# A change to a kernel

A Trainium2 kernel in raw Bass. Each change is traced through the code before it is run; then its result is given, and at the end why.

## The inputs

From the reference program:

~~~python
kernel_name = 'mk_macaron_d1_jaxref_r8_591c04'
~~~

The reference program's inputs, by name, type and shape:

~~~text
L0_attn_x: float32 [4, 512, 128]
L0_attn_Wa: float32 [128, 16]
L0_attn_ba: float32 [16]
L0_attn_We: float32 [128, 16]
L0_attn_be: float32 [16]
L0_attn_Wi: float32 [128, 128]
L0_attn_Wo: float32 [128, 128]
L0_attn_Wv: float32 [128, 128]
L0_attn_Wout: float32 [128, 128]
L0_attn_chi: float32 [16]
L0_attn_beta_p: float32 [16]
L0_attn_iv_p: float32 [16]
L0_attn_ov_p: float32 [16]
L0_ffn_gate_w: float32 [128, 8]
L0_ffn_Wg: float32 [8, 128, 256]
L0_ffn_Wu: float32 [8, 128, 256]
L0_ffn_Wd: float32 [8, 256, 128]
~~~

## The kernel

This version passes the check below. Parts that the changes do not touch are left out, as marked.

~~~python
import math
from contextlib import ExitStack
import concourse.bass as bass
from concourse import mybir
P = 128
F32 = mybir.dt.float32
F32R = mybir.dt.float32r
F16 = mybir.dt.float16
U32 = mybir.dt.uint32
I32 = mybir.dt.int32
ALU = mybir.AluOpType
ACT = mybir.ActivationFunctionType
AX = mybir.AxisListType
LOWEST = -3.0e38
LN_EPS = 1e-5
SUM_EPS = 1e-8
class Steps:
    def __init__(self, eng, sem, turn=0, per=0):
        self.eng, self.sem, self.before, self.n, self.per = eng, sem, turn * per, 0, per
    def did(self, ins):
        self.n += 1
        ins.then_inc(self.sem, 1)
    def settle(self):
        self.eng.wait_ge(self.sem, self.before + self.n)
    def end_turn(self):
        assert self.n == self.per, (self.n, self.per)
def macaron_block(nc, x_in, Wa, ba, We, be, Wi, Wo, Wv, Wout, chi, beta_p, iv_p, ov_p, gate_w, Wg, Wu, Wd, out):
    B, S, D = x_in.shape
    H = Wa.shape[1]
    DH = D // H
    E, _, I = Wg.shape
    K = max(1, int(S / E * 2))
    C = S // P
    T = B * C
    BE = B * E
    MI = I // P
    G = 4
    HG = H // G
    PAIRS = HG // 2
    VW = 32
    SCORE_SCALE = 1.0 / math.sqrt(DH)
    assert D == P and K == P and S == 512 and DH == 8 and H == 16 and MI == 2 and E == 8 and BE == 32
    with ExitStack() as ctx:
        def sb(name, shape, dt=F32):
            return ctx.enter_context(nc.sbuf_tensor(name, shape, dt))
        def sem(name):
            return ctx.enter_context(nc.semaphore(name))
# ... lines 48 to 56 left out
        bias_row = sb("bias_row", [P, D + 2 * H])
# ... lines 58 to 97 left out
        k_stack = sb("k_stack", [P, G, HG, S], F32R)
        v_ext = sb("v_ext", [P, G, C, HG, VW])
        neg_max = sb("neg_max", [P, G, C, HG])
        max_rows = sb("max_rows", [HG, 2, S], F32R)
        probs = sb("probs", [P, 8, 2, S])
        pick = probs[:].rearrange("p k c s -> p (k c s)").bitcast(F16).rearrange("p (b c e s) -> p b c e s", b=B, c=C, e=E)
        heads_out = sb("heads_out", [P, 2, S])
# ... lines 105 to 119 left out
        parts_dram = nc.dram_tensor("parts_dram", [2, B, H, 4 * DH, S], F32, kind="Internal").ap()
        zero_rows_dram = nc.dram_tensor("zero_rows_dram", [PAIRS, S], F32, kind="Internal").ap()
        ps = ctx.enter_context(nc.psum_tensor("ps", [P, 8, 512], F32))
        consts_made = sem("consts_made")
        pool_consts = sem("pool_consts")
        x_loaded = [sem(f"x_loaded{b}") for b in range(B)]
        gate_loaded = sem("gate_loaded")
        attn_weights_loaded = sem("attn_weights_loaded")
        zero_rows_stored = sem("zero_rows_stored")
        out_stored = sem("out_stored")
        def by(n, name):
            return [sem(f"{name}{i}") for i in range(n)]
# ... lines 132 to 154 left out
        stacks_loaded, max_rows_loaded = by(G, "stacks_loaded"), by(G, "max_rows_loaded")
# ... lines 156 to 160 left out
        probs_used = sem("probs_used")
        values_ready = sem("values_ready")
        heads_copied = sem("heads_copied")
        heads_turned = sem("heads_turned")
        dve_heads = sem("dve_heads")
        heads_normed = sem("heads_normed")
# ... lines 167 to 171 left out
            (heads_turned, 2), (heads_normed, 1)]
        MAX_UNITS = HG * C
        EXP_UNITS = HG * 2
        MAX_AFTER = (1, 2, 2, 2, 2, 2, 2, 3)
        block = ctx.enter_context(nc.Block())
        @block.sync
        def _(sp):
            for b in range(B):
                sp.dma_start(x[:, b * C:(b + 1) * C, :], x_in[b].rearrange("(c p) d -> p c d", p=P)).then_inc(x_loaded[b], 16)
            sp.dma_start(gate_sb[:], gate_w).then_inc(gate_loaded, 16)
            def load_expert(l, e, u):
                sp.dma_start(wg_sb[:, u:u + 1, :], Wg.rearrange("e d i -> d e i")[:, bass.ds(e, 1), :]).then_inc(expert_loaded[l][u], 16)
                sp.dma_start(wu_sb[:, u:u + 1, :], Wu.rearrange("e d i -> d e i")[:, bass.ds(e, 1), :]).then_inc(expert_loaded[l][u], 16)
                sp.dma_start(wd_sb[:, u:u + 1], Wd.rearrange("e (m p) d -> p e m d", p=P)[:, bass.ds(e, 1)]).then_inc(expert_loaded[l][u], 16)
# ... lines 186 to 192 left out
            for n, param in enumerate((beta_p, iv_p, ov_p, chi)):
                each_row = param.rearrange("(h r a) -> h r a", r=1, a=1).broadcast_to([H, DH, 1])
                sp.dma_start(head_params[:, n:n + 1], each_row).then_inc(attn_weights_loaded, 16)
            def load_experts(l):
                with sp.Fori(1, E // 2) as i:
                    for u in range(2):
                        sp.wait_ge(down_done[l], 2 * i + (u - 1))
                        load_expert(l, 2 * i + u, u)
            load_experts(0)
            sp.wait_ge(consts_made, 10)
            sp.dma_start(zero_rows_dram, zeros[0:PAIRS].bitcast(F32).rearrange("p (a t) -> p a t", a=1).broadcast_to([PAIRS, 2, S // 2])).then_inc(zero_rows_stored, 16)
            for b in range(B):
                for qk in range(2):
                    sp.wait_ge(qk_hi_ready, 2 * b + qk + 1)
                    for part in ((0, 1), (0, 2))[qk]:
                        sp.dma_start(parts_dram[qk, b, :, part * DH:(part + 1) * DH], part_hi[:, b % 2, qk, :].bitcast(F32)).then_inc(hi_stored[b % 2][qk], 16)
                    sp.wait_ge(qk_lo_ready, 2 * b + qk + 1)
                    for part in ((2, 3), (1, 3))[qk]:
                        sp.dma_start(parts_dram[qk, b, :, part * DH:(part + 1) * DH], part_lo[:, b % 2, qk, :].bitcast(F32)).then_inc(lo_stored[b % 2][qk], 16)
            def load_stacks(b, g):
                for qk in range(2):
                    rows = parts_dram[qk].rearrange("b (g pp jj) r t -> g jj b r pp t", g=G, pp=PAIRS)
                    for jj in range(2):
                        at = slice(64 * jj, 64 * jj + 4 * DH)
                        stack = q_stack[at, g] if qk == 0 else k_stack[at, g].rearrange("r (pp jj) t -> r jj pp t", jj=2)[:, jj]
                        sp.dma_start(stack.bitcast(F32), rows[g, jj, bass.ds(b, 1)].squeeze(0)).then_inc(stacks_loaded[g], 16)
                for jj in range(2):
                    sp.dma_start(q_stack[64 * jj + 4 * DH:64 * jj + 4 * DH + 1, g].bitcast(F32), zero_rows_dram).then_inc(stacks_loaded[g], 16)
            def load_max_rows(n, g):
                sp.wait_ge(max_rows_ready, n + 1)
                for jj in range(2):
                    sp.dma_start(q_stack[64 * jj + 32:64 * jj + 33, g].bitcast(F32),
                                 max_rows[2 * jj:2 * jj + 2, g % 2, :].bitcast(F32)).then_inc(max_rows_loaded[g], 16)
            for qk in range(2):
                for u in range(2):
                    sp.wait_ge(hi_stored[u][qk], 32 * B // 2)
                    sp.wait_ge(lo_stored[u][qk], 32 * B // 2)
            sp.wait_ge(zero_rows_stored, 16)
            for g in range(3):
                load_stacks(0, g)
            load_max_rows(0, 0)
            def group_loads(b, g, stacks, rows):
                n = b * G + g
                if stacks:
                    sp.wait_ge(scores_ready, n * EXP_UNITS + 1)
                    load_stacks(b if g == 0 else b + 1, (g + 3) % G)
                if rows:
                    load_max_rows(n + 1, (g + 1) % G)
            with sp.Fori(0, B - 1) as b:
                for g in range(G):
                    group_loads(b, g, True, True)
            for g in range(G):
                group_loads(B - 1, g, g == 0, g < G - 1)
            sp.wait_ge(down_done[0], E)
            load_expert(1, 0, 0)
            load_expert(1, 1, 1)
            load_experts(1)
            for b in range(B):
                sp.wait_ge(x_added[1], b + 1)
                sp.dma_start(out[b].rearrange("(c p) d -> p c d", p=P), x[:, b * C:(b + 1) * C, :]).then_inc(out_stored, 16)
            sp.wait_ge(out_stored, 16 * B)
        @block.gpsimd
        def _(pool):
            for counter, start in head_starts:
                pool.sem_inc(counter, start)
            nc.gpsimd.memset(ident[:], 0.0).then_inc(pool_consts, 1)
            nc.gpsimd.memset(row_select[:], 0.0).then_inc(pool_consts, 1)
            nc.gpsimd.memset(v_ext[:], 0.0).then_inc(pool_consts, 1)
            pool.wait_ge(pool_consts, 3)
            nc.gpsimd.affine_select(out=ident[:], in_=ident[:], compare_op=ALU.not_equal, fill=1.0, base=0,
                                    pattern=[[-1, P]], channel_multiplier=1).then_inc(consts_made, 1)
            nc.gpsimd.affine_select(out=row_select[:], in_=row_select[:], compare_op=ALU.not_equal, fill=1.0, base=0,
                                    pattern=[[-1, BE], [0, P]], channel_multiplier=1).then_inc(consts_made, 1)
            nc.gpsimd.iota(token_of_partition[:], pattern=[[P, C]], base=0, channel_multiplier=1,
                           allow_small_or_imprecise_dtypes=True).then_inc(consts_made, 1)
            nc.gpsimd.iota(token_row[:], pattern=[[1, S]], base=0, channel_multiplier=0,
                           allow_small_or_imprecise_dtypes=True).then_inc(consts_made, 1)
            nc.gpsimd.iota(row_i[:, 0:1], pattern=[[0, 1]], base=0, channel_multiplier=1).then_inc(consts_made, 1)
            nc.gpsimd.memset(zeros[:], 0.0).then_inc(consts_made, 1)
            nc.gpsimd.memset(bias_row[:, 0:D], 0.0).then_inc(consts_made, 1)
            pool.wait_ge(consts_made, 7)
            nc.gpsimd.memset(k_stack[:].bitcast(F32), 0.0).then_inc(pool_consts, 1)
            pool.wait_ge(pool_consts, 4)
            for jj in range(2):
                ones_rows = k_stack[64 * jj + 4 * DH:64 * jj + 4 * DH + 1].rearrange("r g (pp jj) t -> r g jj pp t", jj=2)[:, :, jj]
                nc.gpsimd.memset(ones_rows.bitcast(F32), 1.0).then_inc(consts_made, 1)
                pool.wait_ge(consts_made, 8 + jj)
            nc.gpsimd.memset(v_ext[:, :, :, :, DH + 1:DH + 2], 1.0).then_inc(consts_made, 1)
            def halves(l):
                for b in range(B):
                    t = slice(b * C, (b + 1) * C)
                    pool.wait_ge(xn_ready[2 * l], C * (b + 1))
                    nc.gpsimd.tensor_copy(xn_hi[:, t], xn[:, t]).then_inc(pool_halves[l], 1)
                    pool.wait_ge(pool_halves[l], b + 1)
                    nc.gpsimd.tensor_tensor(xn_lo[:, t], xn[:, t], xn_hi[:, t], ALU.subtract).then_inc(halves_ready[l], 1)
            halves(0)
            pool.wait_ge(gates_ready, 2)
            def extend_values(b):
                for g in range(G):
                    if not isinstance(b, int):
                        pool.wait_ge(probs_used, b * (2 * G) + (2 * (g - G) + 4))
                    heads = slice(g * HG, (g + 1) * HG)
                    ex = expression[:, bass.ds(b * C, C), heads].unsqueeze(3)
                    v = vae[:, bass.ds(b * C, C), g * HG * DH:(g + 1) * HG * DH].rearrange("p c (j d) -> p c j d", d=DH)
                    nc.gpsimd.tensor_tensor(v_ext[:, g, :, :, 0:DH], v, ex.broadcast_to([P, C, HG, DH]), ALU.mult).then_inc(values_ready, 1)
                    nc.gpsimd.tensor_copy(v_ext[:, g, :, :, DH:DH + 1], ex).then_inc(values_ready, 1)
            extend_values(0)
            with pool.Fori(1, B) as b:
                extend_values(b)
            halves(1)
        @block.scalar
        def _(act):
            def roots(n):
                for b in range(B):
                    t = slice(b * C, (b + 1) * C)
                    act.wait_ge(var_ready[n], b + 1)
                    nc.scalar.activation(std[:, t], mean_var[:, t, 1], ACT.Sqrt).then_inc(std_ready[n], 1)
            def copy_xnT(n, b):
                act.wait_ge(xn_turned[n], b + 1)
                nc.scalar.copy(xnT[:, b, :], ps[:, b, :]).then_inc(xnT_ready[n], 1)
# ... lines 313 to 318 left out
            def route(l):
                roots(2 * l)
                for b in range(B):
                    copy_xnT(2 * l, b)
                act.wait_ge(shifted_ready[l], 1)
                nc.scalar.activation(expo[:], shifted[:], ACT.Exp).then_inc(exp_ready[l], 1)
                if l == 0:
                    rotation()
                act.wait_ge(topk_turned[l], 1)
                nc.scalar.copy(gateT[:].rearrange("p b e -> p (b e)"), ps[:, 6, 0:BE]).then_inc(topkT_ready[l], 1)
                nc.scalar.copy(indexT[:].rearrange("p b e -> p (b e)"), ps[:, 6, BE:2 * BE]).then_inc(topkT_ready[l], 1)
                for b in range(B):
                    act.wait_ge(index_spread[l], b + 1)
                    banks = slice(2 * (b % 2), 2 * (b % 2) + 2)
                    nc.scalar.copy(index_all[:, b * E:(b + 1) * E, :].rearrange("p e s -> p (e s)"),
                                   ps[:, banks, :].rearrange("p a s -> p (a s)")).then_inc(index_all_ready[l], 1)
                for n in range(2 * B):
                    b, first = n // 2, 4 * (n % 2)
                    act.wait_ge(gathered[l], n + 1)
                    nc.scalar.copy(picked[:, first:first + 4, b, :],
                                   ps[:, 4 + n % 4, :].rearrange("p (e s) -> p e s", e=4)).then_inc(picked_ready[l], 1)
            def experts(l):
                with act.Fori(0, E // 2) as i:
                    for u in range(2):
                        for m in range(MI):
                            act.wait_ge(gate_up_done[l], i * (4 * MI) + (2 * MI * u + 2 * m + 1))
                            act.wait_ge(hidden_ready[l], i * (2 * MI) + (MI * u + m + 1))
                            nc.scalar.activation(silu[:, m, :], ps[:, 4 + 2 * m, :], ACT.Silu).then_inc(silu_ready[l], 1)
                for b in range(B):
                    act.wait_ge(scattered[l], b + 1)
                    nc.scalar.mul(moeT[:, b, :], ps[:, b, :], 0.5).then_inc(moeT_ready[l], 1)
# ... lines 350 to 352 left out
            for b in range(B):
                copy_xnT(1, b)
                for qk in range(2):
                    act.wait_ge(qk_projected, 2 * b + qk + 1)
                    if b >= 2:
                        act.wait_ge(hi_stored[b % 2][qk], 32 * (b // 2))
                    nc.scalar.copy(part_hi[:, b % 2, qk, :], ps[:, 4 + qk, :]).then_inc(qk_hi_ready, 1)
            act.wait_ge(vae_ready, T // 2)
            nc.scalar.activation(gate_exp, vae[:, :, D:], ACT.Exp, scale=-1.0).then_inc(gate_exp_ready, 1)
            def copy_max_rows(n, slot):
                act.wait_ge(max_turned, n + 1)
                nc.scalar.copy(max_rows[:, slot, :], ps[0:HG, 7, :]).then_inc(max_rows_ready, 1)
            copy_max_rows(0, 0)
            def attend(b, g, has_next):
                n = b * G + g
                for k in range(EXP_UNITS):
                    banks = slice(2 + 2 * (k % 2), 4 + 2 * (k % 2))
                    act.wait_ge(scores_ready, n * EXP_UNITS + (k + 2))
                    act.wait_ge(probs_used, n * 2 + (k // 4 + 1))
                    nc.scalar.activation(probs[:, k].rearrange("p c s -> p (c s)"), ps[:, banks, :].rearrange("p c s -> p (c s)"),
                                         ACT.Exp, scale=SCORE_SCALE).then_inc(probs_ready, 1)
                    if k == 1 and has_next:
                        copy_max_rows(n + 1, (g + 1) % 2)
                act.wait_ge(probs_used, n * 2 + 4)
                act.wait_ge(heads_turned, n + 1)
                nc.scalar.copy(heads_out[:, g % 2, :], ps[:, 6, :]).then_inc(heads_copied, 1)
            with act.Fori(0, B - 1) as b:
                for g in range(G):
                    attend(b, g, True)
            for g in range(G):
                attend(B - 1, g, g < G - 1)
            for b in range(B):
                act.wait_ge(combined_turned, b + 1)
                nc.scalar.copy(combinedT[:, b, :], ps[:, b, :]).then_inc(combinedT_ready, 1)
            route(1)
            experts(1)
        @block.vector
        def _(dve):
            def norm_stats(n, b, steps):
                tiles = range(b * C, (b + 1) * C)
                for t in tiles:
                    steps.did(nc.vector.bn_stats(out=stats[:, t, :], in_=x[:, t, :]))
                steps.settle()
                for t in tiles:
                    steps.did(nc.vector.bn_aggr(out=mean_var[:, t, :], in_=stats[:, t, :]))
                steps.settle()
                v = mean_var[:, b * C:(b + 1) * C, 1]
                nc.vector.tensor_scalar(v, v, LN_EPS, None, ALU.add).then_inc(var_ready[n], 1)
            def norm_apply(n, b, steps):
                t0 = slice(b * C, (b + 1) * C)
                dve.wait_ge(std_ready[n], b + 1)
                steps.did(nc.vector.reciprocal(rstd[:, t0], std[:, t0]))
                steps.settle()
                for t in range(b * C, (b + 1) * C):
                    nc.vector.tensor_scalar(xn[:, t, :], x[:, t, :], mean_var[:, t, 0:1], rstd[:, t:t + 1],
                                            ALU.subtract, ALU.mult).then_inc(xn_ready[n], 1)
            def rotation_angles(steps):
                dve.wait_ge(consts_made, 10)
                swapped = swap_rows[:].rearrange("p (h s q) -> p h s q", s=2, q=DH // 2)
                straight = ident[:].rearrange("p (h s q) -> p h s q", s=2, q=DH // 2)
                for s in range(2):
                    nc.vector.tensor_copy(swapped[:, :, s], straight[:, :, 1 - s]).then_inc(swap_ready, 1)
                steps.did(nc.vector.tensor_scalar(row_i[:, 1:2], row_i[:, 0:1], 4, None, ALU.bitwise_and))
                dve.wait_ge(act_rot, 2)
                steps.did(nc.vector.tensor_scalar(hp[:, 0:3], hp[:, 0:3], 1.0, None, ALU.add))
                steps.settle()
                steps.did(nc.vector.tensor_scalar(hp[:, 15:16], row_i[:, 1:2], -0.5, 1.0, ALU.mult, ALU.add))
                steps.did(nc.vector.reciprocal(hp[:, 4:7], hp[:, 0:3]))
                steps.settle()
                steps.did(nc.vector.tensor_scalar(hp[:, 8:9], hp[:, 4:5], -math.pi, math.pi / 2, ALU.mult, ALU.add))
                steps.settle()
                steps.did(nc.vector.scalar_tensor_tensor(out=hp[:, 7:8], in0=hp[:, 8:9], scalar=-1.0, in1=hp[:, 8:9],
                                                         op0=ALU.mult, op1=ALU.min))
                steps.settle()
                nc.vector.tensor_scalar(hp[:, 9:10], hp[:, 7:8], math.pi / 2, None, ALU.add).then_inc(rot_ready, 1)
# ... lines 428 to 442 left out
            def route(l, norm_steps):
                for b in range(B):
                    norm_apply(2 * l, b, norm_steps)
                steps = Steps(dve, dve_route[l])
                logits = ps[:, 4, 0:T * E].rearrange("p (t e) -> p t e", e=E)
                sh, ex, af = (a[:].rearrange("p c b e -> p (c b) e") for a in (shifted, expo, affinity))
                dve.wait_ge(logits_ready[l], 1)
                steps.did(nc.vector.tensor_reduce(top[:], logits, AX.X, ALU.max))
                steps.settle()
                nc.vector.tensor_tensor(sh, logits, top[:].unsqueeze(2).broadcast_to([P, T, E]), ALU.subtract).then_inc(shifted_ready[l], 1)
                dve.wait_ge(exp_ready[l], 1)
                steps.did(nc.vector.tensor_reduce(total[:], ex, AX.X, ALU.add))
                steps.settle()
                steps.did(nc.vector.reciprocal(rtotal[:], total[:]))
                steps.settle()
                nc.vector.tensor_tensor(af, ex, rtotal[:].unsqueeze(2).broadcast_to([P, T, E]), ALU.mult).then_inc(affinity_ready[l], 1)
                if l == 0:
                    rot_steps = Steps(dve, dve_rot)
                    rotation_angles(rot_steps)
                dve.wait_ge(affinity_turned[l], 1)
                steps.did(nc.vector.tensor_copy(work[:, 0, :], ps[0:BE, 5, :]))
                steps.settle()
                for r in range(K // 8):
                    now, then, eight = work[:, r % 2, :], work[:, (r + 1) % 2, :], slice(8 * r, 8 * r + 8)
                    steps.did(nc.vector.max(out=values[:, eight], in_=now))
                    steps.settle()
                    steps.did(nc.vector.match_replace(out=then, in_to_replace=values[:, eight], in_values=now, imm_value=LOWEST))
                    replaced = steps.n
                    steps.did(nc.vector.max_index(out=index_u[:, eight], in_max=values[:, eight], in_values=now))
                    dve.wait_ge(steps.sem, replaced)
                steps.settle()
                nc.vector.tensor_copy(index_f[:], index_u[:]).then_inc(topk_ready[l], 1)
                nc.vector.tensor_copy(index_h[:], index_u[:]).then_inc(topk_ready[l], 1)
                if l == 0:
                    rotation_rows(rot_steps)
                for b in range(B):
                    dve.wait_ge(index_all_ready[l], b + 1)
                    for c in range(C):
                        nc.vector.tensor_scalar(pick[:, b, c], index_all[:, b * E:(b + 1) * E, :], token_of_partition[:, c:c + 1],
                                                None, ALU.is_equal).then_inc(pick_ready[l], 1)
            def experts(l):
                dve.wait_ge(topkT_ready[l], 2)
                with dve.Fori(0, E // 2) as i:
                    for u in range(2):
                        e = 2 * i + u
                        dve.wait_ge(scatter_done[l], 2 * i + (u + 1))
                        for b in range(B):
                            nc.vector.tensor_scalar(place[:, u, b, :], token_row[:], indexT[:, b, bass.ds(e, 1)], None,
                                                    ALU.is_equal).then_inc(scatter_ready[l], 1)
                        for m in range(MI):
                            dve.wait_ge(silu_ready[l], i * (2 * MI) + (MI * u + m + 1))
                            dve.wait_ge(gate_up_done[l], i * (4 * MI) + (2 * MI * u + 2 * m + 2))
                            nc.vector.tensor_tensor(hidden[:, u, m, :], silu[:, m, :], ps[:, 5 - m, :], ALU.mult).then_inc(hidden_ready[l], 1)
                        dve.wait_ge(down_done[l], 2 * i + (u + 1))
                        nc.vector.tensor_tensor(weighted[:], ps[:, 7, :].rearrange("p (b d) -> p b d", b=B),
                                                gateT[:, :, bass.ds(e, 1)].broadcast_to([P, B, D]), ALU.mult).then_inc(weighted_ready[l], 1)
                        dve.wait_ge(weighted_ready[l], 2 * i + (u + 2))
                        nc.vector.tensor_copy(wy_hi[:, u], weighted[:]).then_inc(scatter_ready[l], 1)
                        dve.wait_ge(scatter_ready[l], i * (2 * (B + 2)) + ((B + 2) * u + B + 1))
                        nc.vector.tensor_tensor(wy_lo[:, u], weighted[:], wy_hi[:, u].bitcast(F32), ALU.subtract).then_inc(scatter_ready[l], 1)
            def add_moe(l, b):
                dve.wait_ge(moe_turned[l], b + 1)
                xs = x[:, b * C:(b + 1) * C, :].rearrange("p c d -> p (c d)")
                nc.vector.tensor_tensor(xs, xs, ps[:, 4 + b, :], ALU.add).then_inc(x_added[l], 1)
# ... lines 507 to 516 left out
                norm_stats(1, b, steps)
            for b in range(B):
                norm_apply(1, b, steps)
            for b in range(B):
                for qk in range(2):
                    dve.wait_ge(qk_hi_ready, 2 * b + qk + 1)
                    if b >= 2:
# ... lines 524 to 534 left out
            nc.vector.reciprocal(expression[:], gate_one[:, :, H:]).then_inc(gates_ready, 1)
            nc.vector.tensor_scalar(z_weight[:], gate_one[:, :, 0:H], SUM_EPS, None, ALU.mult).then_inc(gates_ready, 1)
            dve.wait_ge(gates_ready, 2)
            def take_max(n, g, u):
                col, qt = u // C, u % C
                dve.wait_ge(max_scores_ready, n * MAX_UNITS + (u + 1))
                nc.vector.tensor_reduce(neg_max[:, g, qt, col:col + 1], ps[:, u % 2, :], AX.X, ALU.max, negate=True).then_inc(max_taken, 1)
            def norm_heads(b, g, steps):
                n = b * G + g
                dve.wait_ge(heads_turned, n + 3)
                o = ps[:, 7, :].rearrange("p (c j w) -> p c j w", c=C, j=HG)
                zw = z_weight[:, bass.ds(b * C, C), g * HG:(g + 1) * HG]
                steps.did(nc.vector.tensor_tensor(den_a[:], o[:, :, :, DH + 1], zw, ALU.mult))
                steps.settle()
                steps.did(nc.vector.tensor_tensor(den_b[:], o[:, :, :, DH], den_a[:], ALU.add))
                steps.settle()
                steps.did(nc.vector.reciprocal(den_r[:], den_b[:]))
                steps.settle()
                dst = combined[:, bass.ds(b * C, C), g * HG * DH:(g + 1) * HG * DH].rearrange("p c (j d) -> p c j d", j=HG)
                nc.vector.tensor_tensor(dst, o[:, :, :, 0:DH], den_r[:].unsqueeze(3).broadcast_to([P, C, HG, DH]),
                                        ALU.mult).then_inc(heads_normed, 1)
            for g in range(2):
                for u in range(MAX_UNITS):
                    take_max(g, g, u)
            def attend(b, last):
                steps = Steps(dve, dve_heads, b, 3 * G)
                for g in range(G):
                    n = b * G + g
                    for u in range(MAX_UNITS):
                        if not last or g < 2:
                            take_max(n + 2, (g + 2) % G, u)
                        if u == 9 and g > 0:
                            norm_heads(b, g - 1, steps)
                norm_heads(b, G - 1, steps)
                steps.end_turn()
            with dve.Fori(0, B - 1) as b:
                attend(b, False)
            attend(B - 1, True)
            steps = Steps(dve, dve_norm[2])
            for b in range(B):
                dve.wait_ge(attention_out, b + 1)
# ... lines 576 to 584 left out
        def _(pe):
            def chunk(c):
                return slice(c * P, (c + 1) * P)
            def turn_xn(n, b):
                for c in range(C):
                    pe.wait_ge(xn_ready[n], C * b + c + 1)
                    last = nc.tensor.transpose(ps[:, b, chunk(c)], xn[:, C * b + c, :], ident[:])
                last.then_inc(xn_turned[n], 1)
            def route(l):
                for b in range(B):
                    turn_xn(2 * l, b)
                pe.wait_ge(gate_loaded, 16)
                for b in range(B):
                    pe.wait_ge(xnT_ready[2 * l], b + 1)
                    for c in range(C):
                        col = (c * B + b) * E
                        last = nc.tensor.matmul(ps[:, 4, col:col + E], xnT[:, b, chunk(c)], gate_sb[:], start=True, stop=True)
                last.then_inc(logits_ready[l], 1)
                pe.wait_ge(affinity_ready[l], 1)
                for c in range(C):
                    last = nc.tensor.transpose(ps[0:BE, 5, chunk(c)], affinity[:, c].rearrange("p b e -> p (b e)"), ident[:])
                last.then_inc(affinity_turned[l], 1)
                if l == 0:
                    pe.wait_ge(swap_ready, 2)
                    pe.wait_ge(attn_weights_loaded, 16 * 12)
                    nc.tensor.matmul(ps[:, 7, 0:D], swap_rows[:], wout_sb[:], start=True, stop=True).then_inc(wout_swapped, 1)
                pe.wait_ge(topk_ready[l], 2)
                nc.tensor.transpose(ps[:, 6, 0:BE], values[:], ident[0:BE, 0:BE])
                nc.tensor.transpose(ps[:, 6, BE:2 * BE], index_f[:], ident[0:BE, 0:BE]).then_inc(topk_turned[l], 1)
                for b in range(B):
                    if b >= 2:
                        pe.wait_ge(index_all_ready[l], b - 1)
                    for e in range(E):
                        last = nc.tensor.matmul(ps[:, 2 * (b % 2) + e // 4, chunk(e % 4)], row_select[:, b * E + e, :], index_h[:],
                                                start=True, stop=True)
                    last.then_inc(index_spread[l], 1)
                pe.wait_ge(topkT_ready[l], 2)
                if l == 0:
                    pe.wait_ge(rot_ready, 2)
                for b in range(B):
                    pe.wait_ge(pick_ready[l], C * (b + 1))
                    pe.wait_ge(halves_ready[l], b + 1)
                    for hf in range(2):
                        n = 2 * b + hf
                        if n >= 4:
                            pe.wait_ge(picked_ready[l], n - 3)
                        for c in range(C):
                            for half in (xn_hi, xn_lo):
                                last = nc.tensor.matmul(ps[:, 4 + n % 4, :], half[:, C * b + c, :], pick[:, b, c, 4 * hf:4 * hf + 4, :],
                                                        start=(c == 0 and half is xn_hi), stop=(c == C - 1 and half is xn_lo))
                        last.then_inc(gathered[l], 1)
# ... lines 636 to 683 left out
                    for c in range(C):
                        last = nc.tensor.transpose(ps[:, 4 + b, chunk(c)], moeT[:, b, chunk(c)], ident[:])
                    last.then_inc(moe_turned[l], 1)
            pe.wait_ge(consts_made, 10)
            route(0)
            experts(0)
            for b in range(B):
# ... lines 691 to 707 left out
            def max_scores(n, g, u):
                col, qt = u // C, u % C
                jj, pp = col // 2, col % 2
                pe.wait_ge(max_taken, n * MAX_UNITS + (u + 1))
                nc.tensor.matmul(ps[:, u % 2, :], q_stack[:, g, pp, chunk(qt)], k_stack[:, g, 2 * pp + jj, :],
                                 start=True, stop=True).then_inc(max_scores_ready, 1)
            def turn_max(n, g, normed):
                pe.wait_ge(max_taken, n * MAX_UNITS + (MAX_UNITS + 2))
                pe.wait_ge(heads_normed, normed + 1)
                for qt in range(C):
                    last = nc.tensor.transpose(ps[0:HG, 7, chunk(qt)], neg_max[:, g, qt, :], ident[:])
                last.then_inc(max_turned, 1)
            def scores(n, g, k):
                cp, j = k // 4, k % 4
                pe.wait_ge(probs_ready, n * EXP_UNITS + (k + 1))
                for cc in range(2):
                    last = nc.tensor.matmul(ps[:, 2 + 2 * (k % 2) + cc, :], k_stack[:, g, j, chunk(2 * cp + cc)], q_stack[:, g, j // 2, :],
                                            start=True, stop=True)
                last.then_inc(scores_ready, 1)
                return last
            def products(n, g, cp):
                pe.wait_ge(probs_ready, n * EXP_UNITS + (4 * cp + 4 + 2))
                if cp == 0:
                    pe.wait_ge(values_ready, 2 * n + 2)
                    pe.wait_ge(heads_copied, n + 1)
                for cc in range(2):
                    for j in range(HG):
                        last = nc.tensor.matmul(ps[32 * j:32 * j + 32, 6, :], v_ext[:, g, 2 * cp + cc, j, :], probs[:, 4 * cp + j, cc, :],
                                                start=(cp == 0 and cc == 0), stop=(cp == 1 and cc == 1))
                last.then_inc(probs_used, 1)
            def turn_heads(n, g, rows):
                pe.wait_ge(heads_copied, n + 2)
                pe.wait_ge(max_rows_ready, rows)
                pe.wait_ge(heads_normed, n + 1)
                for qt in range(C):
                    last = nc.tensor.transpose(ps[:, 7, chunk(qt)], heads_out[:, g % 2, chunk(qt)], ident[:])
                last.then_inc(heads_turned, 1)
            def attend(b, last):
                for g in range(G):
                    n = b * G + g
                    pe.wait_ge(max_rows_loaded[g], b * 32 + 32)
                    has_max = not last or g < 2
                    if has_max:
                        pe.wait_ge(stacks_loaded[(g + 2) % G], (b if g < 2 else b + 1) * 96 + 96)
                    u = 0
                    for k in range(EXP_UNITS):
                        scores(n, g, k)
                        if k == 0 and not (last and g == G - 1):
                            turn_max(n + 1, (g + 1) % G, b * G + max(g - 1, 0))
                        if k == 4 and g > 0:
                            turn_heads(n - 1, g - 1, n + (1 if last and g == G - 1 else 2))
                        if k == 5:
                            products(n, g, 0)
                        for _ in range(MAX_AFTER[k] if has_max else 0):
                            max_scores(n + 2, (g + 2) % G, u)
                            u += 1
                    products(n, g, 1)
                turn_heads(b * G + (G - 1), G - 1, b * G + (G if last else G + 1))
            for n in range(2):
                pe.wait_ge(stacks_loaded[n], 96)
                for u in range(MAX_UNITS):
                    max_scores(n, n, u)
                if n == 0:
                    turn_max(0, 0, 0)
            with pe.Fori(0, B - 1) as b:
                attend(b, False)
            attend(B - 1, True)
            pe.wait_ge(heads_normed, B * G + 1)
            for b in range(B):
                for c in range(C):
# ... lines 778 to 786 left out
_INS = ["L0_attn_x", "L0_attn_Wa", "L0_attn_ba", "L0_attn_We", "L0_attn_be", "L0_attn_Wi", "L0_attn_Wo", "L0_attn_Wv",
        "L0_attn_Wout", "L0_attn_chi", "L0_attn_beta_p", "L0_attn_iv_p", "L0_attn_ov_p", "L0_ffn_gate_w", "L0_ffn_Wg",
        "L0_ffn_Wu", "L0_ffn_Wd"]
_OUTS = [((4, 512, 128), "float32")]
def kernel(**inputs):
# ... lines 792 to 797 left out
    for name in _INS:
        a = _np.ascontiguousarray(inputs[name])
        arrays[f"in_{name}_dram"] = a
        args.append(nc.dram_tensor(f"in_{name}_dram", a.shape, _mybir.dt.from_np(a.dtype), kind="ExternalInput").ap())
    for i, (shape, dtype) in enumerate(_OUTS):
        dt = _mybir.dt.from_np(_np.dtype(dtype))
        args.append(nc.dram_tensor(f"out_{i}_dram", shape, dt, kind="ExternalOutput").ap())
# ... lines 805 to 809 left out
~~~

## The check

Each version is built for the chip and then run in the instruction-level simulator with its race detector on. The run must end, and the outputs must be finite and agree with the reference within bounds. A version can fail by a data race, a semaphore race, a deadlock, NaN or inf, wrong values, a read of memory that it has not written, or a refusal by the build. The simulator fills memory that was never written with NaN and refuses most reads of bytes that still belong to an earlier tile. The race detector takes semaphore waits and drains, with what follows from them, as order. Queue order serves between TensorE's matmuls and transposes, except in the row-tile case below; on another engine it does not order a compute instruction's write after an earlier compute instruction's read, whatever the distance. It also counts as data races, when nothing orders them, two engines on one PSUM bank and 32-partition quadrant, reads included; two matmuls from different row tiles of one tiling mode into one bank and quadrant; and two Pool instructions in which different Q7 cores both read or both write the same 16 partitions, the cores being counted from each operand's start partition. A wait on an engine's compute instruction covers its earlier compute instructions. Most reads of SBUF or PSUM bytes last written under another tensor's name are refused, padding included.

## Change 1, to the kernel above

~~~diff
--- before.py
+++ after.py
@@ -122,6 +122,8 @@
         ps = ctx.enter_context(nc.psum_tensor("ps", [P, 8, 512], F32))
         consts_made = sem("consts_made")
         pool_consts = sem("pool_consts")
+        ident_made = sem("ident_made")
+        attention_consts = sem("attention_consts")
         x_loaded = [sem(f"x_loaded{b}") for b in range(B)]
         gate_loaded = sem("gate_loaded")
         attn_weights_loaded = sem("attn_weights_loaded")
@@ -172,7 +174,8 @@
             (heads_turned, 2), (heads_normed, 1)]
         MAX_UNITS = HG * C
         EXP_UNITS = HG * 2
-        MAX_AFTER = (1, 2, 2, 2, 2, 2, 2, 3)
+        MAX_AFTER = (2, 2, 2, 2, 2, 2, 2, 2)
+        NORM_AT = 11
         block = ctx.enter_context(nc.Block())
         @block.sync
         def _(sp):
@@ -199,7 +202,7 @@
                         sp.wait_ge(down_done[l], 2 * i + (u - 1))
                         load_expert(l, 2 * i + u, u)
             load_experts(0)
-            sp.wait_ge(consts_made, 10)
+            sp.wait_ge(consts_made, 5)
             sp.dma_start(zero_rows_dram, zeros[0:PAIRS].bitcast(F32).rearrange("p (a t) -> p a t", a=1).broadcast_to([PAIRS, 2, S // 2])).then_inc(zero_rows_stored, 16)
             for b in range(B):
                 for qk in range(2):
@@ -228,21 +231,20 @@
                     sp.wait_ge(hi_stored[u][qk], 32 * B // 2)
                     sp.wait_ge(lo_stored[u][qk], 32 * B // 2)
             sp.wait_ge(zero_rows_stored, 16)
+            sp.wait_ge(attention_consts, 3)
             for g in range(3):
                 load_stacks(0, g)
             load_max_rows(0, 0)
-            def group_loads(b, g, stacks, rows):
-                n = b * G + g
-                if stacks:
+            load_stacks(0, 3)
+            load_max_rows(1, 1)
+            with sp.Fori(0, B - 1) as b:
+                for step in range(1, G + 1):
+                    n = b * G + step
                     sp.wait_ge(scores_ready, n * EXP_UNITS + 1)
-                    load_stacks(b if g == 0 else b + 1, (g + 3) % G)
-                if rows:
-                    load_max_rows(n + 1, (g + 1) % G)
-            with sp.Fori(0, B - 1) as b:
-                for g in range(G):
-                    group_loads(b, g, True, True)
-            for g in range(G):
-                group_loads(B - 1, g, g == 0, g < G - 1)
+                    load_stacks(b + 1, (step + 3) % G)
+                    load_max_rows(n + 1, (step + 1) % G)
+            for step in range(1, G - 1):
+                load_max_rows((B - 1) * G + step + 1, step + 1)
             sp.wait_ge(down_done[0], E)
             load_expert(1, 0, 0)
             load_expert(1, 1, 1)
@@ -257,10 +259,10 @@
                 pool.sem_inc(counter, start)
             nc.gpsimd.memset(ident[:], 0.0).then_inc(pool_consts, 1)
             nc.gpsimd.memset(row_select[:], 0.0).then_inc(pool_consts, 1)
-            nc.gpsimd.memset(v_ext[:], 0.0).then_inc(pool_consts, 1)
-            pool.wait_ge(pool_consts, 3)
+            pool.wait_ge(pool_consts, 1)
             nc.gpsimd.affine_select(out=ident[:], in_=ident[:], compare_op=ALU.not_equal, fill=1.0, base=0,
-                                    pattern=[[-1, P]], channel_multiplier=1).then_inc(consts_made, 1)
+                                    pattern=[[-1, P]], channel_multiplier=1).then_inc(ident_made, 1)
+            pool.wait_ge(pool_consts, 2)
             nc.gpsimd.affine_select(out=row_select[:], in_=row_select[:], compare_op=ALU.not_equal, fill=1.0, base=0,
                                     pattern=[[-1, BE], [0, P]], channel_multiplier=1).then_inc(consts_made, 1)
             nc.gpsimd.iota(token_of_partition[:], pattern=[[P, C]], base=0, channel_multiplier=1,
@@ -269,15 +271,16 @@
                            allow_small_or_imprecise_dtypes=True).then_inc(consts_made, 1)
             nc.gpsimd.iota(row_i[:, 0:1], pattern=[[0, 1]], base=0, channel_multiplier=1).then_inc(consts_made, 1)
             nc.gpsimd.memset(zeros[:], 0.0).then_inc(consts_made, 1)
-            nc.gpsimd.memset(bias_row[:, 0:D], 0.0).then_inc(consts_made, 1)
-            pool.wait_ge(consts_made, 7)
-            nc.gpsimd.memset(k_stack[:].bitcast(F32), 0.0).then_inc(pool_consts, 1)
-            pool.wait_ge(pool_consts, 4)
-            for jj in range(2):
-                ones_rows = k_stack[64 * jj + 4 * DH:64 * jj + 4 * DH + 1].rearrange("r g (pp jj) t -> r g jj pp t", jj=2)[:, :, jj]
-                nc.gpsimd.memset(ones_rows.bitcast(F32), 1.0).then_inc(consts_made, 1)
-                pool.wait_ge(consts_made, 8 + jj)
-            nc.gpsimd.memset(v_ext[:, :, :, :, DH + 1:DH + 2], 1.0).then_inc(consts_made, 1)
+            def attention_constants():
+                nc.gpsimd.memset(bias_row[:, 0:D], 0.0).then_inc(pool_consts, 1)
+                nc.gpsimd.memset(v_ext[:], 0.0).then_inc(pool_consts, 1)
+                nc.gpsimd.memset(k_stack[:].bitcast(F32), 0.0).then_inc(pool_consts, 1)
+                pool.wait_ge(pool_consts, 5)
+                nc.gpsimd.memset(v_ext[:, :, :, :, DH + 1:DH + 2], 1.0).then_inc(attention_consts, 1)
+                for jj in range(2):
+                    pool.wait_ge(attention_consts, 1 + jj)
+                    ones_rows = k_stack[64 * jj + 4 * DH:64 * jj + 4 * DH + 1].rearrange("r g (pp jj) t -> r g jj pp t", jj=2)[:, :, jj]
+                    nc.gpsimd.memset(ones_rows.bitcast(F32), 1.0).then_inc(attention_consts, 1)
             def halves(l):
                 for b in range(B):
                     t = slice(b * C, (b + 1) * C)
@@ -286,6 +289,8 @@
                     pool.wait_ge(pool_halves[l], b + 1)
                     nc.gpsimd.tensor_tensor(xn_lo[:, t], xn[:, t], xn_hi[:, t], ALU.subtract).then_inc(halves_ready[l], 1)
             halves(0)
+            attention_constants()
+            pool.wait_ge(attention_consts, 3)
             pool.wait_ge(gates_ready, 2)
             def extend_values(b):
                 for g in range(G):
@@ -363,8 +368,11 @@
                 act.wait_ge(max_turned, n + 1)
                 nc.scalar.copy(max_rows[:, slot, :], ps[0:HG, 7, :]).then_inc(max_rows_ready, 1)
             copy_max_rows(0, 0)
-            def attend(b, g, has_next):
-                n = b * G + g
+            def copy_heads(n, slot):
+                act.wait_ge(probs_used, n * 2 + 4)
+                act.wait_ge(heads_turned, n + 1)
+                nc.scalar.copy(heads_out[:, slot, :], ps[:, 6, :]).then_inc(heads_copied, 1)
+            def attend(n, g, has_before, has_next):
                 for k in range(EXP_UNITS):
                     banks = slice(2 + 2 * (k % 2), 4 + 2 * (k % 2))
                     act.wait_ge(scores_ready, n * EXP_UNITS + (k + 2))
@@ -373,14 +381,15 @@
                                          ACT.Exp, scale=SCORE_SCALE).then_inc(probs_ready, 1)
                     if k == 1 and has_next:
                         copy_max_rows(n + 1, (g + 1) % 2)
-                act.wait_ge(probs_used, n * 2 + 4)
-                act.wait_ge(heads_turned, n + 1)
-                nc.scalar.copy(heads_out[:, g % 2, :], ps[:, 6, :]).then_inc(heads_copied, 1)
+                    if k == 3 and has_before:
+                        copy_heads(n - 1, (g - 1) % 2)
+            attend(0, 0, False, True)
             with act.Fori(0, B - 1) as b:
-                for g in range(G):
-                    attend(b, g, True)
-            for g in range(G):
-                attend(B - 1, g, g < G - 1)
+                for step in range(1, G + 1):
+                    attend(b * G + step, step % G, True, True)
+            for step in range(1, G):
+                attend((B - 1) * G + step, step, True, step < G - 1)
+            copy_heads(B * G - 1, 1)
             for b in range(B):
                 act.wait_ge(combined_turned, b + 1)
                 nc.scalar.copy(combinedT[:, b, :], ps[:, b, :]).then_inc(combinedT_ready, 1)
@@ -407,7 +416,8 @@
                     nc.vector.tensor_scalar(xn[:, t, :], x[:, t, :], mean_var[:, t, 0:1], rstd[:, t:t + 1],
                                             ALU.subtract, ALU.mult).then_inc(xn_ready[n], 1)
             def rotation_angles(steps):
-                dve.wait_ge(consts_made, 10)
+                dve.wait_ge(ident_made, 1)
+                dve.wait_ge(consts_made, 5)
                 swapped = swap_rows[:].rearrange("p (h s q) -> p h s q", s=2, q=DH // 2)
                 straight = ident[:].rearrange("p (h s q) -> p h s q", s=2, q=DH // 2)
                 for s in range(2):
@@ -517,6 +527,7 @@
                 norm_stats(1, b, steps)
             for b in range(B):
                 norm_apply(1, b, steps)
+            dve.wait_ge(attention_consts, 3)
             for b in range(B):
                 for qk in range(2):
                     dve.wait_ge(qk_hi_ready, 2 * b + qk + 1)
@@ -539,37 +550,47 @@
                 col, qt = u // C, u % C
                 dve.wait_ge(max_scores_ready, n * MAX_UNITS + (u + 1))
                 nc.vector.tensor_reduce(neg_max[:, g, qt, col:col + 1], ps[:, u % 2, :], AX.X, ALU.max, negate=True).then_inc(max_taken, 1)
-            def norm_heads(b, g, steps):
+            def norm_heads(b, g, steps, between):
                 n = b * G + g
                 dve.wait_ge(heads_turned, n + 3)
                 o = ps[:, 7, :].rearrange("p (c j w) -> p c j w", c=C, j=HG)
                 zw = z_weight[:, bass.ds(b * C, C), g * HG:(g + 1) * HG]
                 steps.did(nc.vector.tensor_tensor(den_a[:], o[:, :, :, DH + 1], zw, ALU.mult))
+                between()
                 steps.settle()
                 steps.did(nc.vector.tensor_tensor(den_b[:], o[:, :, :, DH], den_a[:], ALU.add))
+                between()
                 steps.settle()
                 steps.did(nc.vector.reciprocal(den_r[:], den_b[:]))
+                between()
                 steps.settle()
                 dst = combined[:, bass.ds(b * C, C), g * HG * DH:(g + 1) * HG * DH].rearrange("p c (j d) -> p c j d", j=HG)
                 nc.vector.tensor_tensor(dst, o[:, :, :, 0:DH], den_r[:].unsqueeze(3).broadcast_to([P, C, HG, DH]),
                                         ALU.mult).then_inc(heads_normed, 1)
+            def attend(b, step, steps, has_max):
+                n = b * G + step
+                units = iter(range(MAX_UNITS) if has_max else ())
+                def take(count):
+                    for _ in range(count):
+                        u = next(units, None)
+                        if u is not None:
+                            take_max(n + 2, (step + 2) % G, u)
+                take(NORM_AT)
+                if step > 0:
+                    norm_heads(b, step - 1, steps, lambda: take(1))
+                take(MAX_UNITS)
             for g in range(2):
                 for u in range(MAX_UNITS):
                     take_max(g, g, u)
-            def attend(b, last):
+            attend(0, 0, None, True)
+            with dve.Fori(0, B - 1) as b:
                 steps = Steps(dve, dve_heads, b, 3 * G)
-                for g in range(G):
-                    n = b * G + g
-                    for u in range(MAX_UNITS):
-                        if not last or g < 2:
-                            take_max(n + 2, (g + 2) % G, u)
-                        if u == 9 and g > 0:
-                            norm_heads(b, g - 1, steps)
-                norm_heads(b, G - 1, steps)
+                for step in range(1, G + 1):
+                    attend(b, step, steps, True)
                 steps.end_turn()
-            with dve.Fori(0, B - 1) as b:
-                attend(b, False)
-            attend(B - 1, True)
+            steps = Steps(dve, dve_heads, B - 1, 3 * G)
+            for step in range(1, G + 1):
+                attend(B - 1, step, steps, step < 2)
             steps = Steps(dve, dve_norm[2])
             for b in range(B):
                 dve.wait_ge(attention_out, b + 1)
@@ -611,6 +632,7 @@
                 pe.wait_ge(topk_ready[l], 2)
                 nc.tensor.transpose(ps[:, 6, 0:BE], values[:], ident[0:BE, 0:BE])
                 nc.tensor.transpose(ps[:, 6, BE:2 * BE], index_f[:], ident[0:BE, 0:BE]).then_inc(topk_turned[l], 1)
+                pe.wait_ge(consts_made, 5)
                 for b in range(B):
                     if b >= 2:
                         pe.wait_ge(index_all_ready[l], b - 1)
@@ -684,7 +706,7 @@
                     for c in range(C):
                         last = nc.tensor.transpose(ps[:, 4 + b, chunk(c)], moeT[:, b, chunk(c)], ident[:])
                     last.then_inc(moe_turned[l], 1)
-            pe.wait_ge(consts_made, 10)
+            pe.wait_ge(ident_made, 1)
             route(0)
             experts(0)
             for b in range(B):
@@ -713,7 +735,8 @@
                                  start=True, stop=True).then_inc(max_scores_ready, 1)
             def turn_max(n, g, normed):
                 pe.wait_ge(max_taken, n * MAX_UNITS + (MAX_UNITS + 2))
-                pe.wait_ge(heads_normed, normed + 1)
+                if normed is not None:
+                    pe.wait_ge(heads_normed, normed)
                 for qt in range(C):
                     last = nc.tensor.transpose(ps[0:HG, 7, chunk(qt)], neg_max[:, g, qt, :], ident[:])
                 last.then_inc(max_turned, 1)
@@ -725,16 +748,16 @@
                                             start=True, stop=True)
                 last.then_inc(scores_ready, 1)
                 return last
-            def products(n, g, cp):
+            def products(n, g, cp, cc):
                 pe.wait_ge(probs_ready, n * EXP_UNITS + (4 * cp + 4 + 2))
-                if cp == 0:
+                if cp == 0 and cc == 0:
                     pe.wait_ge(values_ready, 2 * n + 2)
                     pe.wait_ge(heads_copied, n + 1)
-                for cc in range(2):
-                    for j in range(HG):
-                        last = nc.tensor.matmul(ps[32 * j:32 * j + 32, 6, :], v_ext[:, g, 2 * cp + cc, j, :], probs[:, 4 * cp + j, cc, :],
-                                                start=(cp == 0 and cc == 0), stop=(cp == 1 and cc == 1))
-                last.then_inc(probs_used, 1)
+                for j in range(HG):
+                    last = nc.tensor.matmul(ps[32 * j:32 * j + 32, 6, :], v_ext[:, g, 2 * cp + cc, j, :], probs[:, 4 * cp + j, cc, :],
+                                            start=(cp == 0 and cc == 0), stop=(cp == 1 and cc == 1))
+                if cc == 1:
+                    last.then_inc(probs_used, 1)
             def turn_heads(n, g, rows):
                 pe.wait_ge(heads_copied, n + 2)
                 pe.wait_ge(max_rows_ready, rows)
@@ -742,36 +765,42 @@
                 for qt in range(C):
                     last = nc.tensor.transpose(ps[:, 7, chunk(qt)], heads_out[:, g % 2, chunk(qt)], ident[:])
                 last.then_inc(heads_turned, 1)
-            def attend(b, last):
-                for g in range(G):
-                    n = b * G + g
-                    pe.wait_ge(max_rows_loaded[g], b * 32 + 32)
-                    has_max = not last or g < 2
-                    if has_max:
-                        pe.wait_ge(stacks_loaded[(g + 2) % G], (b if g < 2 else b + 1) * 96 + 96)
-                    u = 0
-                    for k in range(EXP_UNITS):
-                        scores(n, g, k)
-                        if k == 0 and not (last and g == G - 1):
-                            turn_max(n + 1, (g + 1) % G, b * G + max(g - 1, 0))
-                        if k == 4 and g > 0:
-                            turn_heads(n - 1, g - 1, n + (1 if last and g == G - 1 else 2))
-                        if k == 5:
-                            products(n, g, 0)
-                        for _ in range(MAX_AFTER[k] if has_max else 0):
-                            max_scores(n + 2, (g + 2) % G, u)
-                            u += 1
-                    products(n, g, 1)
-                turn_heads(b * G + (G - 1), G - 1, b * G + (G if last else G + 1))
+            def attend(b, step, first=False, last_batch=False):
+                g, n = step % G, b * G + step
+                pe.wait_ge(max_rows_loaded[g], (b + step // G) * 32 + 32)
+                has_max = not last_batch or step < 2
+                if has_max:
+                    pe.wait_ge(stacks_loaded[(g + 2) % G], (b + (step + 2) // G) * 96 + 96)
+                has_next = not last_batch or step < G - 1
+                u = 0
+                for k in range(EXP_UNITS):
+                    scores(n, g, k)
+                    if k == 0 and has_next:
+                        turn_max(n + 1, (g + 1) % G, None if first else n)
+                    if not first and k in (1, 2):
+                        products(n - 1, (g - 1) % G, 1, k - 1)
+                    if k in (5, 6):
+                        products(n, g, 0, k - 5)
+                    if not first and k == 4:
+                        turn_heads(n - 1, g - 1, n + (2 if has_next else 1))
+                    for _ in range(MAX_AFTER[k] if has_max else 0):
+                        max_scores(n + 2, (g + 2) % G, u)
+                        u += 1
             for n in range(2):
                 pe.wait_ge(stacks_loaded[n], 96)
                 for u in range(MAX_UNITS):
                     max_scores(n, n, u)
                 if n == 0:
-                    turn_max(0, 0, 0)
+                    turn_max(0, 0, None)
+            attend(0, 0, first=True)
             with pe.Fori(0, B - 1) as b:
-                attend(b, False)
-            attend(B - 1, True)
+                for step in range(1, G + 1):
+                    attend(b, step)
+            for step in range(1, G):
+                attend(B - 1, step, last_batch=True)
+            for cc in range(2):
+                products(B * G - 1, G - 1, 1, cc)
+            turn_heads(B * G - 1, G - 1, B * G)
             pe.wait_ge(heads_normed, B * G + 1)
             for b in range(B):
                 for c in range(C):
~~~

### Trace

1. Hunks in order.
   - New semaphores `ident_made` and `attention_consts`.
   - `MAX_AFTER` becomes eight 2s (sum 16), and `NORM_AT = 11` is new.
   - SP waits `consts_made` 5 before the zero-row store and `attention_consts` 3 before `load_stacks`. Its load loop runs steps 1..4.
   - Pool signals `ident` alone. The `bias_row`, `v_ext` and `k_stack` constants move after `halves(0)`.
   - ACT peels group 0 and copies heads of n-1 after exp k=3 of group n.
   - DVE waits are renamed; `norm_heads` gets takes between its steps; the loop runs steps 1..4.
   - PE waits `ident_made` at the top and `consts_made` 5 before `row_select`. Second-half products of group n-1 move to k=1,2 of group n, and `turn_max` waits `heads_normed >= normed`.

2. Constant counts. `consts_made` now comes from the `row_select` select, three iotas and the `zeros` memset: 5, matching the waits of 5. `pool_consts` comes from `ident`, `row_select`, `bias_row`, `v_ext` and `k_stack`: 5, matching `pool.wait_ge(pool_consts, 5)`. `attention_consts` comes from the `v_ext` ones and two ones rows: 3. `pool.wait_ge(pool_consts, 1)` can only mean the `ident` memset, the first increment on one FIFO engine. The counts close.

3. Do different Q7 cores race on Pool? The ones rows start at partitions 32 and 96 with one partition, so core 0 writes partitions that other cores wrote in the big memset. The Trainium skill's GPSIMD page says consecutive Pool instructions are no barrier between cores. `pool.wait_ge(pool_consts, 5)` and then `pool.wait_ge(attention_consts, 1 + jj)` put completion in between, and `pool.wait_ge(attention_consts, 3)` precedes `extend_values`. Ordered.

4. Readers of the moved constants.
   - `k_stack` is written next by SP loads, after `sp.wait_ge(attention_consts, 3)`. PE reads it after `stacks_loaded`.
   - `v_ext` is read after `values_ready`, which Pool raises after the constants.
   - `bias_row` columns 0:D: a DVE use after `dve.wait_ge(attention_consts, 3)` is covered. Its reader is in left-out lines.
   - `row_select`: PE waits 5 just before. `zeros`: SP waits 5.
   - `ident`, `row_i` and the token rows on DVE: both waits stand at the head of `rotation_angles`, before `pick` and `place`.
   - Could the late Pool work hang? `halves(0)` needs only `xn_ready[0]`, which DVE produces without it. No cycle appears.
   - A left-out wait of `consts_made` above 5 would hang; none is printed.

5. Starting values, deduced from the waits: `probs_ready` 2, `scores_ready` 1, `probs_used` 2, `max_taken` 2, `heads_copied` 1. Printed: `heads_turned` 2, `heads_normed` 1.

6. SP loads. Before the loop: stacks 0,1,2, rows 0, stacks 3, rows 1.
   - b=0 step 1: n=1 waits `scores_ready` 9, so all eight scores of group 0 are done. It then loads slot 0 with batch 1 and rows 2 into slot 2.
   - Step 4: n=4 loads slot 3 with batch 1, then rows 5 into slot 1.
   - b=2 step 4: n=12 loads slot 3 with batch 3, then rows 13. The tail loads rows 14 and 15.
   - PE at n=2 wants `stacks_loaded[0]` >= 192, given by SP step 1. At n=4 it wants `max_rows_loaded[0]` >= 64, given by rows 4 at step 3. At n=13 it wants `stacks_loaded[3]` 384 (four loads of six DMAs) and `max_rows_loaded[1]` 128 (rows 1,5,9,13). All arrive.
   - Rows n+1 overwrite the zero row only after `turn_max(n+1)`, which waited for every max of n+1. Thus `max_scores` has read it.

7. PE against ACT for group n, middle case n=5.
   - k=0: `scores`, then `turn_max(6)`. ACT does exp 0 and 1, then copies rows 6.
   - k=1 waits `probs_ready` 42. `products(4, 0, 1, 0)` also wants 4*8+10 = 42, meaning exp 7 of group 4.
   - k=2 issues cc=1 and raises `probs_used` to 12.
   - ACT after exp 3 runs `copy_heads(4, 1)`, which waits `probs_used` 12 and `heads_turned` 5 (turn of group 2). Both come earlier in PE order.
   - k=4: `scores` needs only exp 2, and `turn_heads(4)` waits `heads_copied` 6, given by that copy. Exp 4 wants `probs_used` 12, already reached, so `probs[4..7]` is not overwritten while products read it.
   - k=5: `products(5, 1, 0, 0)` waits `heads_copied` 6, so bank 6 has been read before the `start` matmul.
   - No cycle. Accumulation is split by matmuls to other banks only, so the bits in bank 6 stay. All products use 128 rows and differ in column tile.

8. Bank 7. `turn_max(n+1)` waits `heads_normed >= n`: start 1 plus norms 0..n-2. Is the last reader covered? `turn_heads(n-2)` was the last head write there and `norm_heads(n-2)` its reader, so yes.
   - n=1: value 1, no norm needed. Rows of group 1 were copied, since `max_rows_loaded[1]` is awaited at the head of the step.
   - `turn_heads(n-1)` waits `max_rows_ready` n+2, meaning rows n+1 are copied. With no next group, n+1 = 16 at n=15, the exact total.
   - `turn_max(0, 0, None)` and `turn_max(1, ...)` drop a wait that only the starting value met. Between them, `max_rows_loaded[0]` shows that the copy of rows 0 is done.

9. DVE against PE. DVE takes u=0..10, then waits `heads_turned` n+2 for `norm_heads` of n-1. PE issues `turn_heads(n-1)` at k=4 before max units 8 and 9, and unit 10 follows k=5. PE may issue unit u once unit u-2 is taken; units 11 and 12 go ahead, and 13 needs unit 11, which `between()` takes after `den_a`. That wait was met long before. No deadlock.
   - The last batch has maxima only at step 1 (n=13, for group 15), alike on both engines. Group 2's maxima are in the peeled step, 3..14 in the loop.

10. DVE scratch. `den_r` is rewritten in the next norm after an earlier read. The next norm follows `turn_heads`, which waits `heads_normed` for the previous final multiply. `den_a` and `den_b` are covered the same way. Step counts: 4 norms of 3 give 12 = `3 * G`; the last batch starts from 36.
   - `next(units, None)` tests for None, so u=0 is not lost.

11. Slots at g=0. `(g - 1) % 2` is 1 in ACT, and in PE `heads_out[:, g % 2]` with g=-1 also gives 1. Group n-1 is odd there, and the final copy uses slot 1 for group 15. The `max_rows` slot is rewritten for n+1 after the row load of n-1, which PE awaited before the scores of n-1.

12. End. `products(15, ...)` wants `probs_ready` 130 = 2+128. The final `copy_heads` wants `probs_used` 34 = 2+32. `turn_heads(15)` wants `heads_copied` 17, `max_rows_ready` 16 and `heads_normed` 16 (norm 14, in DVE step 3). The last PE wait is 17. All are reached.

13. Pool reuse of `v_ext`: b=1 g=0 waits `probs_used` 4, the second half of group 0, now issued in step 1. `products(4, ...)` wants `values_ready` 10 at step 4. Fine.

14. Weighing: no fault follows from the printed lines. The riskiest new access is `turn_max` writing bank 7 under the reduced wait. It is closed by `pe.wait_ge(heads_normed, normed)` with normed = n, which counts norm n-2. The remaining doubt is left-out waits or readers of the moved constants. The forecast is a pass.

Verdict before the run: it passes the check (chance of passing: 87 in 100).

### Result

The version passed the check.

## Why change 1 passed

A near version failed with a data race:

~~~text
RaceCondition: Serialization hazard (Pool instruction with Q7 core 2 writing SBUF partitions 32-47 then Pool instruction with Q7 core 0 writing SBUF partitions 32-47): the earlier instruction is Pool instruction #25 and engine Pool is only synchronized with Pool instructions through #24 when the current instruction issues; two Q7 cores both reading, or both writing, the same 16 SBUF partitions at the same time can corrupt data and hang the Pool engine (seen on trn2 hardware). Make the Pool engine wait for the earlier instruction's completion before it issues the current one.
Earlier instruction:
[cut]
~~~

From that version to this one:

~~~diff
--- before.py
+++ after.py
@@ -279,7 +279,7 @@
                 nc.gpsimd.memset(v_ext[:, :, :, :, DH + 1:DH + 2], 1.0).then_inc(attention_consts, 1)
                 for jj in range(2):
+                    pool.wait_ge(attention_consts, 1 + jj)
                     ones_rows = k_stack[64 * jj + 4 * DH:64 * jj + 4 * DH + 1].rearrange("r g (pp jj) t -> r g jj pp t", jj=2)[:, :, jj]
                     nc.gpsimd.memset(ones_rows.bitcast(F32), 1.0).then_inc(attention_consts, 1)
-                    pool.wait_ge(attention_consts, 2 + jj)
             def halves(l):
                 for b in range(B):
@@ -291,4 +291,5 @@
             halves(0)
             attention_constants()
+            pool.wait_ge(attention_consts, 3)
             pool.wait_ge(gates_ready, 2)
             def extend_values(b):
@@ -527,4 +528,5 @@
             for b in range(B):
                 norm_apply(1, b, steps)
+            dve.wait_ge(attention_consts, 3)
             for b in range(B):
                 for qk in range(2):
~~~

The easiest place to break was the new order inside `attention_constants()`. The ones memset `v_ext[:, :, :, :, DH + 1:DH + 2]` starts at partition 0, so core 2 writes partitions 32-47. The first `ones_rows` memset starts at partition `64 * jj + 4 * DH` = 32, and cores count from the operand's start, so core 0 writes there. `pool.wait_ge(attention_consts, 1 + jj)`, standing before each of these memsets, waits for 1 and then 2, so each earlier memset has completed.

The near version had only `pool.wait_ge(attention_consts, 2 + jj)` after each memset. Nothing then stood between the `v_ext` ones memset and the first `ones_rows`. The message fits: core 2, then core 0, on 32-47, with Pool synchronized only through #24. That is likely the `k_stack` memset, covered by `pool.wait_ge(pool_consts, 5)`, and #25 is likely the `v_ext` ones memset. Different buffers do not help, since the rule counts partitions.

The rule comes from the message; the Trainium skill's GPSIMD page adds that consecutive Pool instructions are no barrier between cores. The kernel before the change was protected by order: the `v_ext` ones memset came last, after `pool.wait_ge(consts_made, 8 + jj)`.

On a chip. No chip run of this version is shown, and a pass in the simulator leaves that open.

The trace in hindsight. Step 3 decided it: it quoted `pool.wait_ge(attention_consts, 1 + jj)`. It tied the overlap to "the big memset" and did not name the `v_ext` ones memset, the pair that the wait separates for the first `ones_rows`.

Step 7 is false in "`copy_heads(4, 1)`": at n=5, g is 1 and `(g - 1) % 2` is 0, so the slot is 0, which `heads_out[:, g % 2]` in `turn_heads(4)` also uses. Its semaphore values recount correctly.

Step 4 left the `bias_row` reader and any unseen `consts_made` wait open, and step 5 deduced starting values from waits; the pass settles these for the simulator.

To carry over. When Pool memsets are reordered, compare each neighbouring pair whose operands start at different partitions, even in different buffers, and check that a Pool wait on the earlier one's completion stands before the later one.
